# A change to a kernel

A Trainium2 kernel in raw Bass. Each change is traced through the code before it is run; then its result is given, and at the end why.

## The inputs

From the reference program:

~~~python
kernel_name = 'mk_prb_d1_jaxref_r8_83dc16'
~~~

The reference program's inputs, by name, type and shape:

~~~text
L0_attn_hidden_states: float32 [4, 1024, 256]
L0_attn_w_q: float32 [256, 256]
L0_attn_w_k: float32 [256, 256]
L0_attn_w_v: float32 [256, 256]
L0_attn_w_o: float32 [256, 256]
L0_attn_eg_w1: float32 [64, 256]
L0_attn_eg_b1: float32 [64]
L0_attn_eg_w2: float32 [1, 64]
L0_attn_eg_b2: float32 [1]
L0_attn_memory_gate: float32 [16]
L0_attn_fine_memories: float32 [4, 16, 16, 16]
L0_attn_fine_memory_norms: float32 [4, 16, 16]
L0_ffn_gate_weight: float32 [8, 256]
L0_ffn_w_gate: float32 [8, 176, 256]
L0_ffn_w_up: float32 [8, 176, 256]
L0_ffn_w_down: float32 [8, 256, 176]
L0_ffn_sw_gate: float32 [352, 256]
L0_ffn_sw_up: float32 [352, 256]
L0_ffn_sw_down: float32 [256, 352]
~~~

## The kernel

This version passes the check below. Parts that the changes do not touch are left out, as marked.

~~~python
import numpy as np
import concourse.bass as bass
from concourse import mybir
from contextlib import ExitStack
F32 = mybir.dt.float32
F32R = mybir.dt.float32r
BF16 = mybir.dt.bfloat16
I32 = mybir.dt.int32
ALU = mybir.AluOpType
ACT = mybir.ActivationFunctionType
AX = mybir.AxisListType
P = 128
B, SEQ, H = 4, 1024, 256
T = B * SEQ
NTA = T // P
NT = SEQ // P
NS = 2
ST = SEQ // NS
TS = ST // P
KC = H // P
NH, HD, NM = 16, 16, 4
HH = NH // KC
HE = HD + 1
E, F, FS = 8, 176, 352
TOP = 2
FC = F // 2
G1 = H // 4
EPS = 1e-6
LN_EPS = 1e-5
NP = NH // 2
PP = NP // KC
# ... lines 32 to 34 left out
WN = CC + 2 * (NM + 1)
BP = 512 // WN
NB3 = -(-NP // BP)
SF = (P, P, FS - 2 * P)
# ... lines 39 to 44 stand in the diff
WQKV = KC * 3 * H
W_PIECE, Q_PIECE = WUP // B, WQKV // B
D_PIECE = E * 2 * H // B
def places(nc, scope):
    def sb(name, shape, dt=F32):
        return scope.enter_context(nc.sbuf_tensor(name, shape, dt))
    def bank(name):
        return scope.enter_context(nc.psum_tensor(name, [P, 512], F32))
    def sem(name):
        return scope.enter_context(nc.semaphore(name))
# ... lines 55 to 59 left out
def chain(eng, done, before=0):
    links = [0]
    def link(ins):
        links[0] += 1
# ... lines 64 to 70 stand in the diff
        x_in = [sb(f"x_in{u}", [P, NT, H]) for u in range(2)]
        xn = [sb(f"xn{u}", [P, NT, H]) for u in range(2)]
# ... lines 73 to 75 left out
        sd = [sb(f"sd{i}", [P, len(SF), H], F32R) for i in range(2)]
        stage_w = sb("stage_w", [P, W_PIECE + Q_PIECE])
        stage_d = sb("stage_d", [FC, D_PIECE])
# ... lines 79 to 86 stand in the diff
        ln_eps, half_neg, neg = sb("ln_eps", [P, NT]), sb("half_neg", [P, NT]), sb("neg", [P, NT])
        varp, rstd, shift = sb("varp", [P, NT]), sb("rstd", [P, NT]), sb("shift", [P, NT])
        logit = sb("logit", [P, NT, E])
        r_b, r_c = sb("r_b", [P, NT, E]), sb("r_c", [P, NT, E])
        r_s = sb("r_s", [P, TOP, NT, E])
        r_m = sb("r_m", [P, 4, NT])
        mask = sb("mask", [P, NT + 1, E], BF16)
# ... lines 94 to 105 stand in the diff
            taken[buffer] += size
            return part if m is None else part.rearrange("p (n m) -> p n m", m=m)
# ... lines 108 to 111 left out
        blk_first, blk_e, start = (carve("w", NI) for _ in range(3))
# ... lines 113 to 116 left out
        exs = silu[:, 0, 0:TOP * NTA * E].rearrange("p (k t e) -> p k t e", k=TOP, e=E)
        moved = hf[:, 0, 0:TOP * NTA * E].rearrange("p (t e) -> p t e", e=E)
        ps_a = [bank(f"t_a{i}") for i in range(2)]
        ps_g = [bank(f"t_g{i}") for i in range(2)]
        ps_u = [bank(f"t_u{i}") for i in range(2)]
# ... lines 122 to 130 stand in the diff
        s_g, s_u, s_silu, s_gu, s_hh, s_hl, s_y, s_base = (
            sem("t_g"), sem("t_u"), sem("t_silu"), sem("t_gu"), sem("t_hh"), sem("t_hl"), sem("t_y"),
            sem("t_base"))
        s_lgT, s_lg, s_mask, s_pre, s_pos, s_slot = (
            sem("t_lgT"), sem("t_lg"), sem("t_mask"), sem("t_pre"), sem("t_pos"), sem("t_slot"))
        s_tab, s_exp = sem("t_tab"), sem("t_exp")
        s_wh, s_wl, s_dve, s_pool = sem("t_wh"), sem("t_wl"), sem("t_dve"), sem("t_pool")
        POOL_LINKS = 3
        NB = NS * len(SF)
        per_batch = [
            (s_stage, 48), (s_bst[0], 16), (s_bst[1], 16), (s_mv, 1),
# ... lines 142 to 148 stand in the diff
        st_g = flat[0][:, 0:n_g].rearrange("p (k n) -> p k n", k=KC)
        st_u = flat[0][:, n_g:n_g + n_u].rearrange("p (k n) -> p k n", k=KC)
        st_d = flat[1][:, 0:len(SF) * H].rearrange("p (f n) -> p f n", f=len(SF))
# ... lines 152 to 161 left out
        def _(sp):
            def tokens(u, index):
                sp.dma_start(x_in[u][:, :, :], x_tok[bass.ds(index, 1), :, :, :]
                             .rearrange("b p t c -> p (b t) c")).then_inc(s_x[u], 16)
            sp.wait_ge(s_x[0], 16)
            tokens(0, 0)
            sp.dma_start(st_g, d["sg_t"].rearrange("(k p) n -> p k n", p=P)).then_inc(s_sw, 16)
            sp.dma_start(st_u, d["su_t"].rearrange("(k p) n -> p k n", p=P)).then_inc(s_sw, 16)
# ... lines 170 to 181 stand in the diff
                                 ).then_inc(s_stage, 16)
                    sp.dma_start(stage_w[:, W_PIECE:], d["w_qkv"][:, bass.ds((b - 2) * Q_PIECE, Q_PIECE)]
                                 ).then_inc(s_stage, 16)
                    sp.dma_start(stage_d[:, :], d["wd_all"][:, bass.ds((b - 2) * D_PIECE, D_PIECE)]
                                 ).then_inc(s_stage, 16)
                    sp.wait_ge(s_xn, b * NT + NT)
                    sp.dma_start(xn_d[bass.ds(b - 2, 1), :, :, :].rearrange("b p t c -> p (b t) c"),
                                 xn[u][:, :, :]).then_inc(s_xst[u], 16)
# ... lines 190 to 200 stand in the diff
        @block.tensor
        def _(pe):
            pe.wait_ge(s_pro, 1)
# ... lines 204 to 209 stand in the diff
                    for s in range(NS):
                        pe.wait_ge(s_xn, b * NT + (s + 1) * TS)
                        for kc in range(KC):
                            if s:
                                pe.wait_ge(s_xl, b * NS * KC + kc + 1)
                            else:
                                pe.wait_ge(s_lg, b * NS)
                            for j in range(TS):
                                mm = pe.transpose(ps_a[kc][:, j * P:(j + 1) * P],
                                                  xn[u][:, s * TS + j, kc * P:(kc + 1) * P],
                                                  c["ident"][:, :])
                            mm.then_inc(s_xT, 1)
                    def hidden(k):
# ... lines 223 to 225 left out
                        if k % len(SF) == 0:
                            pe.wait_ge(s_xl, b * NS * KC + (s + 1) * KC)
                        pe.wait_ge(s_silu, b * NB + k - 1)
                        if k == 0:
                            pe.wait_ge(s_pos, b)
                        for kc in range(KC):
                            mm = three(pe, ps_g[k % 2][0:rows, :],
                                       [sg[i][:, kc, f * P:f * P + rows] for i in range(2)],
                                       [xT[i][:, kc, sup] for i in range(2)], kc == 0, kc == KC - 1)
                        mm.then_inc(s_g, 1)
                        rows = SF[f]
                        pe.wait_ge(s_gu, b * NB + k - 1)
                        for kc in range(KC):
                            mm = three(pe, ps_u[k % 2][0:rows, :],
                                       [su[i][:, kc, f * P:f * P + rows] for i in range(2)],
                                       [xT[i][:, kc, sup] for i in range(2)], kc == 0, kc == KC - 1)
                        mm.then_inc(s_u, 1)
                    def logits(s):
                        pe.wait_ge(s_silu, b * NB + s * len(SF) + 1)
                        pe.wait_ge(s_xl, b * NS * KC + KC + s + 1)
                        if s:
# ... lines 247 to 253 stand in the diff
                    def down(s):
                        pe.wait_ge(s_hl, b * NB + (s + 1) * len(SF))
# ... lines 256 to 261 stand in the diff
                                           [sd[i][0:SF[f], f, :] for i in range(2)],
                                           f == 0, f == len(SF) - 1)
                            if j % 2:
                                mm.then_inc(s_y, 1)
                    hidden(0)
# ... lines 267 to 274 stand in the diff
                    down(1)
                    pe.wait_ge(s_mask, b + 1)
                    pe.wait_ge(s_silu, b * NB + NB)
                    pe.matmul(ps_g[0][:, 0:(NT + 1) * E], before_bf[:, :],
                              mask[:, :, :], start=True, stop=False)
                    for i in range(NT):
                        mm = pe.matmul(ps_g[0][:, (i + 1) * E:(NT + 1) * E], ones_bf[:, :],
# ... lines 282 to 287 stand in the diff
                act.dma_start(to, source).then_inc(c["s_load"], 16)
# ... lines 289 to 293 left out
            def normed(b, u, stored):
                act.wait_ge(s_rstd, b + 1)
                act.wait_ge(s_xst[u], stored)
# ... lines 297 to 301 left out
            with act.Fori(0, B // 2) as it:
                for u in range(2):
                    b = it * 2 + (2 + u)
                    for s in range(NS):
                        for kc in range(KC):
                            act.wait_ge(s_xT, b * NS * KC + s * KC + kc + 1)
                            act.activation(xT[0][:, kc, s * ST:(s + 1) * ST], ps_a[kc][:, :],
                                           ACT.Copy).then_inc(s_xh, 1)
                    def silu_of(k):
                        s, f = k // len(SF), SF_ORDER[k % len(SF)]
                        act.wait_ge(s_g, b * NB + k + 1)
                        act.wait_ge(s_gu, b * NB + k - 1)
# ... lines 314 to 320 stand in the diff
                        s, f = k // len(SF), SF_ORDER[k % len(SF)]
                        act.wait_ge(s_gu, b * NB + k + 1)
                        act.wait_ge(s_y, b * 2 * NS + 2 * s)
                        act.activation(hT[0][0:SF[f], f, :], hf[0:SF[f], k % 2, :], ACT.Copy).then_inc(s_hh, 1)
                    def logits_out(s):
                        act.wait_ge(s_lgT, b * NS + s + 1)
                        act.wait_ge(s_slot, b)
# ... lines 328 to 338 left out
                    act.wait_ge(s_stage, b * 48 + 48)
                    for part, st, size in pieces:
                        act.activation(w[part][0][:, bass.ds((b - 2) * size, size)], st, ACT.Copy).then_inc(s_wh, 1)
# ... lines 342 to 347 left out
                    normed(b + 1, 1 - u, (it + 1 + u) * 16)
            act.wait_ge(s_slot, B + 2)
            act.wait_ge(s_wl, (B + 2) * 3)
# ... lines 351 to 357 stand in the diff
            dve.memset(ln_eps[:, :], LN_EPS)
            dve.memset(neg[:, :], -1.0)
            dve.memset(half_neg[:, :], -0.5).then_inc(s_neg, 1)
            def norm_stats(b, u, loaded):
                dve.wait_ge(s_x[u], loaded)
                dve.wait_ge(s_xn, b * NT)
                for t in range(NT):
                    ins = dve.bn_stats(stats[:, t, :], x_in[u][:, t, :])
                ins.then_inc(s_st, 1)
                dve.wait_ge(s_st, b + 1)
                dve.memset(tick[:, :], 0.0)
                for t in range(NT):
                    ins = dve.bn_aggr(meanvar[:, t, :], stats[:, t, :])
                ins.then_inc(s_mv, 1)
            norm_stats(2, 0, 32)
            dve.wait_ge(c["s_load"], c["n_load"] * 16)
            dve.tensor_copy(before_bf[:, :], c["before"][:, :]).then_inc(s_pro, 1)
# ... lines 375 to 380 stand in the diff
                    link, links = chain(dve, s_dve, b * TOKEN_LINKS)
                    for s in range(NS):
                        for kc in range(KC):
                            sup = slice(s * ST, (s + 1) * ST)
                            dve.wait_ge(s_xh, b * NS * KC + s * KC + kc + 1)
                            dve.tensor_tensor(xT[1][:, kc, sup], ps_a[kc][:, :],
                                              xT[0][:, kc, sup].bitcast(F32), ALU.subtract).then_inc(s_xl, 1)
                    def rows_of(k):
                        f = SF_ORDER[k % len(SF)]
                        dve.wait_ge(s_silu, b * NB + k + 1)
                        dve.wait_ge(s_u, b * NB + k + 1)
                        dve.wait_ge(s_hl, b * NB + k - 1)
                        dve.tensor_tensor(hf[0:SF[f], k % 2, :], ps_u[k % 2][0:SF[f], :],
                                          silu[0:SF[f], k % 2, :], ALU.mult).then_inc(s_gu, 1)
                    def low(k):
                        f = SF_ORDER[k % len(SF)]
                        dve.wait_ge(s_hh, b * NB + k + 1)
                        dve.tensor_tensor(hT[1][0:SF[f], f, :], hf[0:SF[f], k % 2, :],
                                          hT[0][0:SF[f], f, :].bitcast(F32), ALU.subtract).then_inc(s_hl, 1)
# ... lines 400 to 417 stand in the diff
                        dve.tensor_tensor(w[part][1][:, at], st, w[part][0][:, at].bitcast(F32),
                                          ALU.subtract).then_inc(s_wl, 1)
                    low(4)
                    rows_of(5)
                    low(5)
# ... lines 423 to 454 left out
                    link(dve.tensor_tensor(pos[:, :, :], pos[:, :, :],
                                           c["region"][:, :].unsqueeze(1).broadcast_to([P, NT, E]), ALU.add))
                    dve.tensor_tensor(r_b[:, :, :], r_s[:, 0, :, :], pos[:, :, :], ALU.mult)
                    link(dve.tensor_tensor(r_c[:, :, :], r_s[:, 1, :, :], pos[:, :, :], ALU.mult))
                    dve.tensor_reduce(slot_f[:, 0, :], r_b[:, :, :], AX.X, ALU.add)
                    link(dve.tensor_reduce(slot_f[:, 1, :], r_c[:, :, :], AX.X, ALU.add))
# ... lines 461 to 475 stand in the diff
            link(dve.tensor_copy(count_i[:, :], count_f[:, :]))
            link(dve.tensor_scalar(count_i[:, :], count_i[:, :], 7, None, ALU.logical_shift_right))
# ... lines 478 to 487 left out
            link(dve.tensor_tensor(tmp[:, :, :], oh[:, :, :], per_block(first[:, 0:E]), ALU.mult))
            link(dve.tensor_reduce(blk_first[:, :], tmp[:, :, :], AX.X, ALU.add))
# ... lines 490 to 497 stand in the diff
            digit = [e_f[:, j:j + (passes - 1) * UNROLL + 1:UNROLL] for j in range(UNROLL + 2)]
            link(dve.tensor_copy(pack[:, :], digit[UNROLL + 1]))
            for j in reversed(range(UNROLL + 1)):
# ... lines 501 to 506 stand in the diff
                                   shift_e[:, :].unsqueeze(1).broadcast_to([P, TOP * NTA, E]), ALU.mult))
# ... lines 508 to 510 left out
            link(dve.tensor_scalar(moved_s[:, :], moved_s[:, :], float(2 * P), None, ALU.add))
# ... lines 512 to 523 left out
        def _(pool):
# ... lines 525 to 528 left out
            pool.wait_ge(s_neg, 1)
            def scale_and_shift(b):
                link, links = chain(pool, s_pool, b * POOL_LINKS)
                pool.wait_ge(s_mv, b + 1)
                link(pool.tensor_tensor(varp[:, :], meanvar[:, :, 1], ln_eps[:, :], ALU.add))
# ... lines 534 to 555 stand in the diff
        sb, bank, sem = places(nc, scope)
        xg = [sb(f"xg{i}", [P, H]) for i in range(UNROLL)]
        g_i = [sb(f"g_i{i}", [P, 1], I32) for i in range(UNROLL)]
        xb = [[sb(f"xb{q}{i}", [P, KC, P], F32R) for i in range(2)] for q in range(2)]
        silu = [sb(f"silu2{q}", [P, F]) for q in range(2)]
# ... lines 561 to 566 left out
        ps_y = [bank(f"e_y{q}") for q in range(2)]
        s_tab, s_init = sem("e_tab"), sem("e_init")
# ... lines 569 to 602 stand in the diff
            sp.wait_ge(s_y, SLOTS + 3)
            sp.dma_start(grouped_y[SLOTS:SLOTS + 1, :, :].rearrange("i p c -> p (i c)"), y_sb[0][:, :]
# ... lines 605 to 612 stand in the diff
                for kc in range(KC):
                    mm = pe.transpose(ps_x[q][:, kc * P:(kc + 1) * P], xg[j_buf][:, kc * P:(kc + 1) * P],
                                      c["ident"][:, :])
                mm.then_inc(s_xT, 1)
            pe.wait_ge(s_init, 1)
            for j in range(2):
                pe.wait_ge(s_ga[j], 16)
                transposed(j, j)
            def down(at_dn, n, q):
                pe.wait_ge(s_hl, n - 1)
                pe.wait_ge(s_y, n - 3)
                for f in range(2):
                    cols = bass.ds(at_dn + f * H, H)
                    mm = three(pe, ps_y[q][:, 0:H], [hb[q][i][:, f, :] for i in range(2)],
                               [w["wd"][i][:, cols] for i in range(2)], f == 0, f == 1)
                mm.then_inc(s_dn, 1)
            with pe.Fori(0, SLOTS // UNROLL) as it:
# ... lines 630 to 633 left out
                at = [columns(-2), columns(-1), columns(0)]
                for u in range(UNROLL):
# ... lines 636 to 638 left out
                    pe.wait_ge(s_xl, n + 1)
                    pe.wait_ge(s_h, n - 1)
                    for kc in range(KC):
                        cols = bass.ds(at_up + kc * E * 2 * F, 2 * F)
                        mm = three(pe, ps_up[q][:, 0:2 * F], [xb[q][i][:, kc, :] for i in range(2)],
# ... lines 644 to 651 left out
                    for f in range(2):
                        mm = pe.transpose(ps_h[o][0:FC, f * P:(f + 1) * P], h_sb[o][:, f * FC:(f + 1) * FC],
                                          c["ident"][:, :])
                    mm.then_inc(s_hT, 1)
            word = pe.value_load(c["pack"][0:1, SLOTS // UNROLL:SLOTS // UNROLL + 1],
                                 min_val=0, max_val=E ** (UNROLL + 2) - 1)
# ... lines 658 to 680 left out
        def _(dve):
# ... lines 682 to 684 left out
            for i in range(2):
                ins = (dve.tensor_scalar(hb[0][i][:, :, :], c["ident"][0:FC, :].unsqueeze(1).broadcast_to([FC, 2, P]),
                                       0.0, None, ALU.mult))
            ins.then_inc(s_init, 1)
            for j in range(2):
                dve.wait_ge(s_xh, 5 + j)
                dve.tensor_tensor(xb[j][1][:, :, :], ps_x[j][:, 0:H].rearrange("p (k n) -> p k n", k=KC),
                                  xb[j][0][:, :, :].bitcast(F32), ALU.subtract).then_inc(s_xl, 1)
            def result(n, q, stored):
                dve.wait_ge(s_dn, n - 1)
                dve.wait_ge(s_yst[q], stored)
                dve.tensor_copy(y_sb[q][:, :], ps_y[q][:, 0:H]).then_inc(s_y, 1)
            with dve.Fori(0, SLOTS // UNROLL) as it:
                for u in range(UNROLL):
                    n = it * UNROLL + (u + 4)
                    q, o = u % 2, (u - 1) % 2
                    dve.wait_ge(s_silu, n + 1)
                    dve.wait_ge(s_hT, n - 1)
                    dve.tensor_tensor(h_sb[q][:, :], ps_up[q][:, F:2 * F], silu[q][:, :],
                                      ALU.mult).then_inc(s_h, 1)
                    dve.wait_ge(s_xh, n + 3)
                    dve.tensor_tensor(xb[q][1][:, :, :], ps_x[q][:, 0:H].rearrange("p (k n) -> p k n", k=KC),
                                      xb[q][0][:, :, :].bitcast(F32), ALU.subtract).then_inc(s_xl, 1)
# ... lines 708 to 711 left out
            result(SLOTS + 4, 0, SLOTS * 8 + 16)
        @block.gpsimd
        def _(pool):
            for signal, count in start_at:
# ... lines 716 to 724 stand in the diff
                                        bass.IndirectOffsetOnAxis(ap=g_i[buf][:, :], axis=0)
                                        ).then_inc(s_ga[buf], 16)
# ... lines 727 to 738 stand in the diff
    fill = {t: [] for t in range(NT)}
# ... lines 740 to 777 left out
NR = 8
RING = [x for x in ATT_ORDER if x[0] not in ("weights", "split", "fine")]
TURN = {use: n for n, use in enumerate(RING)}
def attention_phase(nc, d, c, w):
    with ExitStack() as scope:
        sb, bank_, sem = places(nc, scope)
        x_in = c["x_in"]
# ... lines 785 to 813 left out
        prod, part = sb("prod", [P, NP, NM, 2 * HD]), sb("part", [P, NP, 2, 2 * HD])
# ... lines 815 to 827 left out
        s_dve, s_pool = sem("a_dve"), sem("a_pool")
        s_tick, s_qtot = sem("a_tick"), sem("a_qtot")
        s_ga = [sem(f"a_ga{i}") for i in range(4)]
        s_x = c["s_x"]
# ... lines 832 to 837 left out
        s_xh, s_xl, s_v = sem("a_xh"), sem("a_xl"), sem("a_v")
        s_elu, s_elu_used, s_sq, s_sk = sem("a_elu"), sem("a_elu_used"), sem("a_sq"), sem("a_sk")
        s_ph, s_pl, s_st = ({what: sem(f"a_{n}_{what}") for what in ("q", "k")} for n in ("ph", "pl", "st"))
        s_first = {what: sem(f"a_first_{what}") for what in ("q", "k")}
        s_with = sem("a_with")
        s_mem, s_zero = sem("a_mem"), sem("a_zero")
# ... lines 844 to 849 left out
        DVE_LINKS, POOL_LINKS = 78, 25
# ... lines 851 to 885 left out
        def use_bank(pe, b, item, items):
# ... lines 887 to 893 left out
            for k, bb in before:
# ... lines 895 to 897 left out
                at = read_count(bb + off, name, m, j)
# ... lines 899 to 924 left out
        def _(sp):
            def fetch(b):
                sp.dma_start(x_in[:, :, :], x_src[bass.ds(b - 1, 1), :, :, :].rearrange("b p t c -> p (b t) c")
                             ).then_inc(s_x, 16)
# ... lines 929 to 963 left out
        def _(pe):
            pe.wait_ge(s_ones, 1)
            for m in range(KC):
                mm = pe.matmul(ring[NR - 1][:, 0:NM], ones[:, :], c["norms"][:, m, :],
# ... lines 968 to 970 left out
            def walk(b, items):
                for item in items:
# ... lines 973 to 978 left out
                    if what == "xT":
                        pe.wait_ge(s_x, bb * 16 + 16)
                        for i in range(TS):
                            mm = pe.transpose(ps[:, i * P:(i + 1) * P],
                                              x_in[:, n * TS + i, j * P:(j + 1) * P], c["ident"][:, :])
                    elif what in ("q", "k"):
                        pe.wait_ge(s_xl, bb * NS * KC + (n + 1) * KC)
                        for kc in range(KC):
                            at = kc * 3 * H + (what == "k") * H + j * P
                            mm = three(pe, ps[:, :], [w["wqkv"][i][:, at:at + P] for i in range(2)],
# ... lines 989 to 1133 left out
        def _(dve):
# ... lines 1135 to 1177 left out
            def walk(b, items):
                link, links = chain(dve, s_dve, b * DVE_LINKS)
                for what, off, n, j in items:
# ... lines 1181 to 1200 left out
                    elif what in ("q", "k"):
# ... lines 1202 to 1216 left out
                        if (what, n, j) == ("q", NS - 1, KC - 1):
                            dve.tensor_tensor(qtot[:, :], qsum[:, :, 0], qsum[:, :, 1], ALU.add).then_inc(s_qtot, 1)
                            dve.wait_ge(s_qtot, bb + 1)
                            for m in range(KC):
                                ins = dve.tensor_scalar(qmean[:, m, :], ones[:, :], qtot[:, m:m + 1], 1.0 / SEQ,
# ... lines 1222 to 1291 left out
                    elif what == "state":
# ... lines 1293 to 1298 left out
                        ins = dve.tensor_tensor(kv[:, :, :].rearrange("p k (h e) -> p k h e", e=HE),
# ... lines 1300 to 1309 left out
                    elif what == "fine":
                        if j == 0:
                            dve.wait_ge(s_att, b * NT + t)
                        half = slice(j * PP, (j + 1) * PP)
# ... lines 1314 to 1324 left out
        def _(pool):
# ... lines 1326 to 1336 left out
            def walk(b, items):
# ... lines 1338 to 1345 left out
                def fetch(t):
                    pool.wait_ge(s_tick, b * NT + t)
                    pool.tensor_tensor(tick_a[:, :], c["lane"][:, :], c["lane"][:, :],
                                       ALU.add).then_inc(s_tick, 1)
                    for k in range(TOP):
                        pool.indirect_dma_start(
                            yg[t % 4][:, k, :], None, d["grouped_y"],
                            bass.IndirectOffsetOnAxis(ap=from_b[:, k, t:t + 1], axis=0)).then_inc(s_ga[t % 4], 16)
# ... lines 1354 to 1374 left out
                assert links[0] == POOL_LINKS, links[0]
            over_batches(pool, walk)
def build(nc, d):
    with ExitStack() as scope:
# ... lines 1379 to 1387 stand in the diff
                loads.append((t[:, :, :], d[name].rearrange("(k p) n -> p k n", p=P)))
# ... lines 1389 to 1391 left out
        c["from"], c["cw"] = sb("from_row", [P, TOP, NTA], I32), sb("cw", [P, TOP, NTA])
        c["x_in"], c["s_x"] = sb("xn_in", [P, NT, H]), sem("a_x")
        w = {"wqkv": [sb(f"wqkv{i}", [P, WQKV], F32R) for i in range(2)]}
        with ExitStack() as experts:
# ... lines 1396 to 1401 stand in the diff
            tokens_phase(nc, d, c, w)
            experts_phase(nc, d, c, w)
        attention_phase(nc, d, c, w)
def kernel(**inputs):
# ... lines 1406 to 1408 left out
    part = np.arange(P)
# ... lines 1410 to 1416 left out
    arrays = {
# ... lines 1418 to 1436 left out
        "causal": np.triu(np.ones((P, P), np.float32)),
        "hi_of": np.stack([(part // 64 == k) & (part // HD % 4 < 2) for k in range(2)], 1).astype(np.float32),
        "lo_of": np.stack([(part // 64 == k) & (part // HD % 4 == 2) for k in range(2)], 1).astype(np.float32),
        "same_head": (part[:, None] // HD == np.arange(HH)[None, :]).astype(np.float32),
# ... lines 1441 to 1454 stand in the diff
    build(nc, d)
    r = _run(nc, [{"in_" + k: v for k, v in arrays.items()}], core_ids=[0])
    return r.results[0]["out"].reshape(B, SEQ, H)
~~~

## The check

Each version is built for the chip and then run in the instruction-level simulator with its race detector on. The run must end, and the outputs must be finite and agree with the reference within bounds. A version can fail by a data race, a semaphore race, a deadlock, NaN or inf, wrong values, a read of memory that it has not written, or a refusal by the build. The simulator fills memory that was never written with NaN and refuses most reads of bytes that still belong to an earlier tile. The race detector takes semaphore waits and drains, with what follows from them, as order. Queue order serves between TensorE's matmuls and transposes, except in the row-tile case below; on another engine it does not order a compute instruction's write after an earlier compute instruction's read, whatever the distance. It also counts as data races, when nothing orders them, two engines on one PSUM bank and 32-partition quadrant, reads included; two matmuls from different row tiles of one tiling mode into one bank and quadrant; and two Pool instructions in which different Q7 cores both read or both write the same 16 partitions, the cores being counted from each operand's start partition. A wait on an engine's compute instruction covers its earlier compute instructions. Most reads of SBUF or PSUM bytes last written under another tensor's name are refused, padding included.

## Change 1, to the kernel above

~~~diff
--- before.py
+++ after.py
@@ -39,6 +39,8 @@
 SF_ORDER = (2, 0, 1)
 NBLK = TOP * T // P + E - 1
 UNROLL = 4
+COLS = E * T // P
+HALF = TOP * NT // 2
 SLOTS = -(-(NBLK + 1) // UNROLL) * UNROLL
 NI = SLOTS + 8
 WUP = KC * E * 2 * F
@@ -64,7 +66,7 @@
         ins.then_inc(done, 1)
         eng.wait_ge(done, before + links[0])
     return link, links
-TOKEN_LINKS = 15
+TOKEN_LINKS = 17
 def tokens_phase(nc, d, c, w):
     with ExitStack() as scope:
         sb, bank, sem = places(nc, scope)
@@ -79,8 +81,7 @@
         silu = sb("silu1", [P, 2, ST])
         hf = sb("hf", [P, 2, ST])
         hT = [sb(f"hT{i}", [P, len(SF), ST], F32R) for i in range(2)]
-        base_sb = c["x_in"][:, :, :].rearrange("p (s t) c -> p s t c", s=NS)
-        logitT = sb("logitT", [P, ST])
+        base_sb = [t[:, :, :].rearrange("p (s t) c -> p s t c", s=NS) for t in x_in]
         stats = sb("stats", [P, NT, 6])
         meanvar = sb("meanvar", [P, NT, 2])
         tick, tick_p, tick_s = sb("tick", [P, 1]), sb("tick_p", [P, 1]), sb("tick_s1", [P, 1])
@@ -94,12 +95,16 @@
         ones_bf, before_bf = sb("ones_bf", [P, P], BF16), sb("before_bf", [P, P], BF16)
         pos = sb("pos", [P, NT, E])
         slot_f = sb("slot_f", [P, TOP, NT])
-        number = [sb(f"number{u}", [P, NT], I32) for u in range(2)]
-        zeros = sb("zeros", [P, E * T // P], I32)
-        slot_i = [sb(f"slot_i{u}", [P, TOP, NT], I32) for u in range(2)]
+        tile_b = sb("tile_b", [P, NT])
+        slot_i = sb("slot_i", [P, TOP * NT], I32)
+        slot_col, slot_row = sb("slot_col", [P, TOP * NT], I32), sb("slot_row", [P, TOP * NT], I32)
+        at_col, at_row = sb("at_col", [P, TOP * NT]), sb("at_row", [P, TOP * NT])
+        spare = c["x_in"][:, :, :].rearrange("p t c -> p (t c)").bitcast(BF16)
+        in_row = spare[:, 0:HALF * 2 * P].rearrange("p (i r n) -> p i r n", i=HALF, r=2)
+        in_col = spare[:, HALF * 2 * P:HALF * (2 * P + COLS)].rearrange("p (i n) -> p i n", i=HALF)
         count_i = sb("count_i", [P, E], I32)
         taken = {"x": 0, "w": 0}
-        old = {"x": x_in[1][:, :, :].rearrange("p t n -> p (t n)"), "w": stage_w[:, :]}
+        old = {"x": xn[1][:, :, :].rearrange("p t n -> p (t n)"), "w": stage_w[:, :]}
         def carve(buffer, n, m=None):
             size = n * (m or 1)
             part = old[buffer][:, taken[buffer]:taken[buffer] + size]
@@ -122,9 +127,9 @@
         ps_y = [bank(f"t_y{i}") for i in range(2)]
         s_const, s_sw, s_swh, s_swl, s_pro = (
             sem("t_const"), sem("t_sw"), sem("t_swh"), sem("t_swl"), sem("t_pro"))
-        s_stage, s_tick, s_zero, s_listed, s_neg = (
-            sem("t_stage"), sem("t_tick"), sem("t_zero"), sem("t_listed"), sem("t_neg"))
-        s_x, s_xst, s_sc = ([sem(f"t_{n}{u}") for u in range(2)] for n in ("x", "xst", "sc"))
+        s_stage, s_tick, s_neg = sem("t_stage"), sem("t_tick"), sem("t_neg")
+        s_hot, s_put, s_list = sem("t_hot"), sem("t_put"), sem("t_list")
+        s_x, s_xst = ([sem(f"t_{n}{u}") for u in range(2)] for n in ("x", "xst"))
         s_bst = [sem(f"t_bst{s}") for s in range(NS)]
         s_st, s_mv, s_rstd, s_xn = sem("t_st"), sem("t_mv"), sem("t_rstd"), sem("t_xn")
         s_xT, s_xh, s_xl = sem("t_xT"), sem("t_xh"), sem("t_xl")
@@ -142,7 +147,7 @@
             (s_rstd, 1), (s_xn, NT), (s_xT, NS * KC), (s_xh, NS * KC), (s_xl, NS * KC), (s_g, NB),
             (s_u, NB), (s_silu, NB), (s_gu, NB), (s_hh, NB), (s_hl, NB), (s_y, 2 * NS), (s_base, 2 * NS),
             (s_lgT, NS), (s_lg, NS), (s_mask, 1), (s_pre, 1), (s_pos, 1), (s_slot, 1), (s_wh, 3),
-            (s_wl, 3), (s_st, 1), (s_tick, 1), (s_dve, TOKEN_LINKS), (s_pool, POOL_LINKS)]
+            (s_wl, 3), (s_st, 1), (s_tick, 2), (s_hot, 2), (s_put, 2), (s_list, 2), (s_dve, TOKEN_LINKS), (s_pool, POOL_LINKS)]
         per_pass = [(s[u], n) for s, n in ((s_x, 16), (s_xst, 16)) for u in range(2)]
         flat = [xn[u][:, :, :].rearrange("p t n -> p (t n)") for u in range(2)]
         n_g, n_u = KC * (FS + E), KC * FS
@@ -170,12 +175,11 @@
             sp.dma_start(st_d[:, 0:2, :], d["sd_t"][0:2 * P, :].rearrange("(f p) n -> p f n", p=P)
                          ).then_inc(s_sw, 16)
             sp.dma_start(st_d[0:SF[2], 2, :], d["sd_t"][2 * P:FS, :]).then_inc(s_sw, 16)
-            sp.wait_ge(s_zero, 1)
-            sp.dma_start(d["lists"].rearrange("(p n) c -> p (n c)", p=P), zeros[:, :]).then_inc(s_listed, 16)
             with sp.Fori(0, B // 2) as it:
                 for u in range(2):
                     b = it * 2 + (2 + u)
-                    sp.wait_ge(s_base, b * 2 * NS)
+                    for s in range(NS):
+                        sp.wait_ge(s_bst[s], b * 16)
                     tokens(1 - u, (b - 1) % B)
                     sp.wait_ge(s_wl, b * 3)
                     sp.dma_start(stage_w[:, 0:W_PIECE], d["w_up"][:, bass.ds((b - 2) * W_PIECE, W_PIECE)]
@@ -190,11 +194,10 @@
                     for s in range(NS):
                         sp.wait_ge(s_base, b * 2 * NS + 2 * (s + 1))
                         sp.dma_start(base_d[bass.ds((b - 2) * NS + s, 1), :, :, :]
-                                     .rearrange("s p t c -> p (s t) c"), base_sb[:, s, :, :]
+                                     .rearrange("s p t c -> p (s t) c"), base_sb[u][:, s, :, :]
                                      ).then_inc(s_bst[s], 16)
             for u in range(2):
                 sp.wait_ge(s_xst[u], (B // 2 + 1) * 16)
-                sp.wait_ge(s_sc[u], B // 2 * 16 * TOP * NT)
             for s in range(NS):
                 sp.wait_ge(s_bst[s], (B + 2) * 16)
             sp.wait_ge(c["s_load"], c["n_load"] * 16)
@@ -204,6 +207,13 @@
             pe.wait_ge(s_swl, len(shared))
             pe.wait_ge(s_swh, len(shared))
             pe.wait_ge(c["s_load"], c["n_load"] * 16)
+            def put(b, half):
+                pe.wait_ge(s_hot, b * 2 + half + 1)
+                for i in range(HALF):
+                    for part in range(2):
+                        mm = pe.matmul(ps_y[half][:, 0:COLS], in_row[:, i, part, :], in_col[:, i, :],
+                                       start=(i == 0 and part == 0), stop=(i == HALF - 1 and part == 1))
+                mm.then_inc(s_put, 1)
             with pe.Fori(0, B // 2) as it:
                 for u in range(2):
                     b = it * 2 + (2 + u)
@@ -247,7 +257,7 @@
                             pe.wait_ge(s_lg, b * NS + s)
                         for j in range(TS):
                             mm = pe.matmul(ps_a[s][:, j * E:(j + 1) * E],
-                                           logitT[SF[2]:SF[2] + E, j * P:(j + 1) * P],
+                                           silu[SF[2]:SF[2] + E, s, j * P:(j + 1) * P],
                                            c["ident"][SF[2]:SF[2] + E, SF[2]:SF[2] + E],
                                            start=True, stop=True)
                         mm.then_inc(s_lgT, 1)
@@ -256,6 +266,8 @@
                         for j in range(TS):
                             if j % 2 == 0:
                                 pe.wait_ge(s_base, b * 2 * NS + 2 * s + j // 2 - 1)
+                                if s == 0:
+                                    pe.wait_ge(s_list, (b - 1) * 2 + j // 2 + 1)
                             for f in range(len(SF)):
                                 mm = three(pe, ps_y[j // 2][:, (j % 2) * H:(j % 2 + 1) * H],
                                            [hT[i][0:SF[f], f, j * P:(j + 1) * P] for i in range(2)],
@@ -267,8 +279,10 @@
                     hidden(1)
                     logits(0)
                     hidden(2)
+                    put(b - 1, 0)
                     hidden(3)
                     hidden(4)
+                    put(b - 1, 1)
                     logits(1)
                     down(0)
                     hidden(5)
@@ -282,6 +296,9 @@
                                        mask[:, i, :].unsqueeze(1).broadcast_to([P, NT - i, E]),
                                        start=False, stop=(i == NT - 1))
                     mm.then_inc(s_pre, 1)
+            pe.wait_ge(s_base, (B + 2) * 2 * NS)
+            for half in range(2):
+                put(B + 1, half)
         @block.scalar
         def _(act):
             for to, source in c["loads"]:
@@ -314,7 +331,7 @@
                         ins = act.activation(silu[0:SF[f], k % 2, :], ps_g[k % 2][0:SF[f], :], ACT.Silu)
                         if f == 2:
                             act.wait_ge(s_lgT, b * NS + s)
-                            ins = act.activation(logitT[SF[2]:SF[2] + E, :],
+                            ins = act.activation(silu[SF[2]:SF[2] + E, k % 2, :],
                                                  ps_g[k % 2][SF[2]:SF[2] + E, :], ACT.Copy)
                         ins.then_inc(s_silu, 1)
                     def high(k):
@@ -351,7 +368,7 @@
             act.activation(ex[:, :, :], c["dist"][:, :, :], ACT.Exp).then_inc(s_exp, 1)
         @block.vector
         def _(dve):
-            dve.memset(zeros[:, :], 0).then_inc(s_zero, 1)
+            dve.memset(c["lists"][:, :], 0)
             dve.memset(ones_bf[:, :], 1.0)
             dve.memset(mask[:, NT, :], 0.0)
             dve.memset(c["run"][:, :], 0.0)
@@ -375,6 +392,10 @@
             for n, (st, parts) in enumerate(shared):
                 dve.wait_ge(s_swh, n + 1)
                 dve.tensor_tensor(parts[1], st, parts[0].bitcast(F32), ALU.subtract).then_inc(s_swl, 1)
+            def listed(b, half):
+                dve.wait_ge(s_put, b * 2 + half + 1)
+                dve.wait_ge(s_list, b * 2 + half)
+                dve.tensor_tensor(c["lists"][:, :], ps_y[half][:, 0:COLS], c["lists"][:, :], ALU.add).then_inc(s_list, 1)
             with dve.Fori(0, B // 2) as it:
                 for u in range(2):
                     b = it * 2 + (2 + u)
@@ -400,18 +421,22 @@
                     def residual(s):
                         for j in range(2):
                             dve.wait_ge(s_y, b * 2 * NS + 2 * s + j + 1)
-                            dve.wait_ge(s_bst[s], b * 16)
                             t = s * TS + 2 * j
-                            dve.tensor_tensor(base_sb[:, s, 2 * j:2 * j + 2, :],
+                            dve.tensor_tensor(base_sb[u][:, s, 2 * j:2 * j + 2, :],
                                               ps_y[j][:, :].rearrange("p (t n) -> p t n", n=H),
                                               x_in[u][:, t:t + 2, :], ALU.add).then_inc(s_base, 1)
                     rows_of(0)
                     rows_of(1)
                     low(0)
+                    rows_of(2)
+                    low(1)
                     norm_stats(b + 1, 1 - u, it * 16 + (32 + 16 * u))
-                    for k in range(2, 5):
-                        rows_of(k)
-                        low(k - 1)
+                    listed(b - 1, 0)
+                    rows_of(3)
+                    low(2)
+                    rows_of(4)
+                    low(3)
+                    listed(b - 1, 1)
                     for n, (part, st, size) in enumerate(pieces):
                         at = bass.ds((b - 2) * size, size)
                         dve.wait_ge(s_wh, b * 3 + n + 1)
@@ -461,15 +486,20 @@
                     dve.tensor_copy(c["slots"][:, :, bass.ds((b - 2) * NT, NT)], slot_f[:, :, :])
                     for k in range(TOP):
                         dve.tensor_copy(c["picks"][:, k, bass.ds((b - 2) * NT, NT), :], r_s[:, k, :, :])
-                    dve.wait_ge(s_sc[u], it * 16 * TOP * NT)
-                    dve.tensor_copy(number[u][:, :], c["number"][:, bass.ds((b - 2) * NT, NT)])
-                    dve.tensor_copy(slot_i[u][:, :, :], slot_f[:, :, :]).then_inc(s_slot, 1)
+                    link(dve.tensor_copy(slot_i[:, :], slot_f[:, :, :].rearrange("p k t -> p (k t)")))
+                    dve.tensor_scalar(slot_col[:, :], slot_i[:, :], 7, None, ALU.logical_shift_right)
+                    link(dve.tensor_scalar(slot_row[:, :], slot_i[:, :], P - 1, None, ALU.bitwise_and))
+                    dve.wait_ge(s_hot, b * 2)
+                    dve.tensor_copy(tile_b[:, :], c["tile_at"][:, bass.ds((b - 2) * NT, NT)])
+                    dve.tensor_copy(at_col[:, :], slot_col[:, :])
+                    dve.tensor_copy(at_row[:, :], slot_row[:, :]).then_inc(s_slot, 1)
                     assert links[0] == TOKEN_LINKS, links[0]
             link, links = chain(dve, s_tab)
             dve.wait_ge(s_slot, B + 2)
             dve.wait_ge(s_base, (B + 2) * 2 * NS)
             dve.wait_ge(s_wl, (B + 2) * 3)
             dve.wait_ge(s_hl, (B + 2) * NB)
+            dve.wait_ge(s_xst[1], (B // 2 + 1) * 16)
             def per_block(x):
                 return x.unsqueeze(1).broadcast_to([P, NI, E])
             link(dve.tensor_scalar(count_f[:, :], c["run"][:, :], float(P - 1), None, ALU.add))
@@ -490,8 +520,7 @@
             link(dve.tensor_reduce(blk_e[:, :], ge[:, :, :], AX.X, ALU.add))
             link(dve.tensor_scalar(blk_e[:, :], blk_e[:, :], -1.0, None, ALU.add))
             link(dve.tensor_tensor(start[:, :], blk[:, :], blk_first[:, :], ALU.subtract))
-            link(dve.tensor_scalar(start[:, :], start[:, :], float(P), None, ALU.mult))
-            link(dve.scalar_tensor_tensor(start[:, :], blk_e[:, :], float(T), start[:, :], ALU.mult, ALU.add))
+            link(dve.scalar_tensor_tensor(start[:, :], blk_e[:, :], float(T // P), start[:, :], ALU.mult, ALU.add))
             link(dve.memset(e_f[:, 0:2], 0.0))
             link(dve.tensor_copy(e_f[:, 2:NI + 2], blk_e[:, :]))
             passes = NI // UNROLL
@@ -501,6 +530,9 @@
                 link(dve.scalar_tensor_tensor(pack[:, :], pack[:, :], float(E), digit[j], ALU.mult, ALU.add))
             link(dve.tensor_copy(c["pack"][:, :], pack[:, :]))
             link(dve.tensor_copy(c["start"][:, :], start[:, :]))
+            listed(B + 1, 0)
+            listed(B + 1, 1)
+            dve.wait_ge(s_list, (B + 2) * 2)
             link(dve.scalar_tensor_tensor(shift_e[:, :], first[:, 0:E], float(P), c["region"][:, :],
                                           ALU.mult, ALU.subtract))
             link(dve.tensor_tensor(moved[:, :, :], c["picks"][:, :, :, :].rearrange("p k t e -> p (k t) e"),
@@ -534,22 +566,27 @@
                 link(pool.tensor_tensor(rstd[:, :], varp[:, :], half_neg[:, :], ALU.pow))
                 link(pool.tensor_tensor(shift[:, :], meanvar[:, :, 0], neg[:, :], ALU.mult))
                 pool.tensor_tensor(shift[:, :], shift[:, :], rstd[:, :], ALU.mult).then_inc(s_rstd, 1)
+            def one_hot(b, half):
+                pool.wait_ge(s_put, b * 2 + half)
+                pool.wait_ge(s_tick, b * 2 + half)
+                pool.tensor_tensor(tick_p[:, :], c["lane"][:, :], c["lane"][:, :], ALU.add).then_inc(s_tick, 1)
+                for i in range(HALF):
+                    n = half * HALF + i
+                    for part, value in enumerate((c["lane"][:, 0:1], tile_b[:, i:i + 1])):
+                        pool.tensor_scalar(in_row[:, i, part, :], c["iota"][:, 0:P], at_row[:, n:n + 1], value,
+                                           ALU.is_equal, ALU.mult)
+                    ins = pool.tensor_scalar(in_col[:, i, :], c["iota"][:, :], at_col[:, n:n + 1], None,
+                                             ALU.is_equal)
+                ins.then_inc(s_hot, 1)
             scale_and_shift(2)
-            pool.wait_ge(s_listed, 16)
             with pool.Fori(0, B // 2) as it:
                 for u in range(2):
                     b = it * 2 + (2 + u)
                     scale_and_shift(b + 1)
                     pool.wait_ge(s_slot, b + 1)
                     pool.wait_ge(c["s_load"], c["n_load"] * 16)
-                    pool.wait_ge(s_tick, b)
-                    pool.tensor_tensor(tick_p[:, :], c["lane"][:, :], c["lane"][:, :],
-                                       ALU.add).then_inc(s_tick, 1)
-                    for t in range(NT):
-                        for k in range(TOP):
-                            pool.indirect_dma_start(
-                                d["lists"], bass.IndirectOffsetOnAxis(ap=slot_i[u][:, k, t:t + 1], axis=0),
-                                number[u][:, t:t + 1], None).then_inc(s_sc[u], 16)
+                    for half in range(2):
+                        one_hot(b, half)
 TABLE_LINKS = 0
 def experts_phase(nc, d, c, w):
     with ExitStack() as scope:
@@ -569,34 +606,23 @@
         tick_s = sb("tick_s", [P, 1])
         tick_e = sb("tick_e", [P, 1])
         s_ga = [sem(f"e_ga{i}") for i in range(UNROLL)]
-        s_tick = sem("e_tick")
-        s_gi = [sem(f"e_gi{i}") for i in range(UNROLL)]
+        s_tick, s_gi = sem("e_tick"), sem("e_gi")
         s_xT, s_xh, s_xl = sem("e_xT"), sem("e_xh"), sem("e_xl")
         s_up, s_silu, s_h, s_hT, s_hh, s_hl = (
             sem("e_up"), sem("e_silu"), sem("e_h"), sem("e_hT"), sem("e_hh"), sem("e_hl"))
         s_dn, s_y, s_yst = sem("e_dn"), sem("e_y"), [sem(f"e_yst{q}") for q in range(2)]
-        start_at = [(s_tick, 4), (s_xT, 4), (s_xh, 4), (s_xl, 4), (s_up, 4), (s_silu, 4), (s_h, 4),
+        start_at = [(s_tick, 4), (s_gi, 4), (s_xT, 4), (s_xh, 4), (s_xl, 4), (s_up, 4), (s_silu, 4), (s_h, 4),
                     (s_hT, 3), (s_hh, 3), (s_hl, 3), (s_dn, 2), (s_y, 2)]
         grouped_y = d["grouped_y"].rearrange("(i p) c -> i p c", p=P)
         block = scope.enter_context(nc.Block())
         @block.sync
         def _(sp):
-            def numbers(j, buf):
-                at = sp.value_load(c["start"][0:1, j], min_val=0, max_val=E * T - P)
-                sp.dma_start(g_i[buf][:, :], d["lists"][bass.ds(at, P), :]).then_inc(s_gi[buf], 16)
-            for j in range(UNROLL):
-                numbers(slice(j, j + 1), j)
-            for j in range(UNROLL, UNROLL + 2):
-                sp.wait_ge(s_ga[j % UNROLL], 16)
-                numbers(slice(j, j + 1), j % UNROLL)
             sp.dma_start(c["x_in"][:, :, :], d["xn"][0:NT * P, :].rearrange("(t p) c -> p t c", p=P)
                          ).then_inc(c["s_x"], 16)
             with sp.Fori(0, SLOTS // UNROLL) as it:
                 for u in range(UNROLL):
                     n = it * UNROLL + (u + 4)
                     q = u % 2
-                    sp.wait_ge(s_ga[(u + 2) % UNROLL], it * 16 + (16 if u < 2 else 32))
-                    numbers(bass.ds(n + 2, 1), (u + 2) % UNROLL)
                     sp.wait_ge(s_y, n - 1)
                     sp.dma_start(grouped_y[bass.ds(n - 4, 1), :, :].rearrange("i p c -> p (i c)"),
                                  y_sb[q][:, :]).then_inc(s_yst[q], 16)
@@ -605,8 +631,6 @@
                          ).then_inc(s_yst[0], 16)
             for q in range(2):
                 sp.wait_ge(s_yst[q], 16 + 8 * SLOTS + (16 if q == 0 else 0))
-            for i in range(UNROLL):
-                sp.wait_ge(s_gi[i], 16 * (SLOTS // UNROLL + 1 + (i < 2)))
         @block.tensor
         def _(pe):
             def transposed(j_buf, q):
@@ -716,9 +740,11 @@
                 pool.sem_inc(signal, count)
             for signal in s_yst:
                 pool.sem_inc(signal, 16)
-            def fetch(buf, seen, loaded):
-                pool.wait_ge(s_gi[buf], loaded)
+            def fetch(j, buf, seen):
+                at = pool.value_load(c["start"][0:1, j], min_val=0, max_val=COLS - 1)
                 pool.wait_ge(s_tick, seen - 1)
+                pool.tensor_copy(g_i[buf][:, :], c["lists"][:, bass.ds(at, 1)]).then_inc(s_gi, 1)
+                pool.wait_ge(s_gi, seen)
                 pool.tensor_tensor(tick_e[:, :], c["lane"][:, :], c["lane"][:, :],
                                    ALU.add).then_inc(s_tick, 1)
                 pool.indirect_dma_start(xg[buf][:, :], None, d["xn"],
@@ -727,12 +753,12 @@
             for j in range(UNROLL + 1):
                 if j == UNROLL:
                     pool.wait_ge(s_xT, 5)
-                fetch(j % UNROLL, 5 + j, 16 + 16 * (j // UNROLL))
+                fetch(slice(j, j + 1), j % UNROLL, 5 + j)
             with pool.Fori(0, SLOTS // UNROLL) as it:
                 for u in range(UNROLL):
                     n = it * UNROLL + (u + 4)
                     pool.wait_ge(s_xT, n + 2)
-                    fetch((u + 1) % UNROLL, n + 6, it * 16 + (32 if u < UNROLL - 1 else 48))
+                    fetch(bass.ds(n + 1, 1), (u + 1) % UNROLL, n + 6)
             for i in range(UNROLL):
                 pool.wait_ge(s_ga[i], 16 * (SLOTS // UNROLL + 1 + (i < 1)))
 def attention_order():
@@ -1379,9 +1405,8 @@
         sb, _, sem = places(nc, scope)
         c = {name: sb(name, list(shape)) for name, shape in (
             ("ident", (P, P)), ("before", (P, P)), ("causal", (P, P)), ("same_head", (P, HH)), ("hi_of", (P, 2)), ("lo_of", (P, 2)), ("rank_e", (P, E)), ("region", (P, E)), ("blk_row", (P, NI)),
-            ("lane", (P, 1)), ("wo", (P, KC, H)), ("w1", (P, KC, G1)), ("b1", (G1, 1)), ("w2", (G1, 1)),
+            ("lane", (P, 1)), ("tile_at", (P, NTA)), ("iota", (P, COLS)), ("wo", (P, KC, H)), ("w1", (P, KC, G1)), ("b1", (G1, 1)), ("w2", (G1, 1)),
             ("b2", (P, 1)), ("gate", (P, NH)), ("norms", (P, KC, NM)))}
-        c["number"] = sb("number", [P, NTA], I32)
         loads = []
         for name, t in c.items():
             if len(t.shape) == 3:
@@ -1396,6 +1421,7 @@
             sb, _, _ = places(nc, experts)
             c["picks"], c["dist"] = sb("picks", [P, TOP, NTA, E]), sb("dist", [P, NTA, E])
             c["slots"], c["run"] = sb("slots", [P, TOP, NTA]), sb("run", [P, E])
+            c["lists"] = sb("lists", [P, COLS], I32)
             c["start"], c["pack"] = sb("start_i", [P, NI], I32), sb("pack_i", [P, NI // UNROLL], I32)
             w["wb"] = [sb(f"wb{i}", [P, WUP], F32R) for i in range(2)]
             w["wd"] = [sb(f"wd{i}", [FC, E * 2 * H], F32R) for i in range(2)]
@@ -1441,14 +1467,14 @@
         "rank_e": np.broadcast_to(np.arange(E, 0, -1).astype(np.float32), (P, E)),
         "region": np.broadcast_to((np.arange(E) * T).astype(np.float32), (P, E)),
         "blk_row": np.broadcast_to(np.arange(NI).astype(np.float32), (P, NI)),
-        "number": (np.arange(NTA)[None, :] * P + part[:, None]).astype(np.int32),
+        "tile_at": np.broadcast_to((np.arange(NTA) * P).astype(np.float32), (P, NTA)),
+        "iota": np.broadcast_to(np.arange(COLS).astype(np.float32), (P, COLS)),
         "lane": part.astype(np.float32).reshape(P, 1),
     }
     nc = _bacc.Bacc("TRN2", target_bir_lowering=False, num_devices=1)
     arrays = {k: np.ascontiguousarray(v) for k, v in arrays.items()}
     d = {k: nc.dram_tensor("in_" + k, v.shape, mybir.dt.from_np(v.dtype), kind="ExternalInput").ap()
          for k, v in arrays.items()}
-    d["lists"] = nc.dram_tensor("d_lists", (E * T, 1), I32, kind="Internal").ap()
     for name, rows in (("xn", T), ("base", T), ("grouped_y", (SLOTS + 1) * P)):
         d[name] = nc.dram_tensor("d_" + name, (rows, H), F32, kind="Internal").ap()
     d["out"] = nc.dram_tensor("out", (T, H), F32, kind="ExternalOutput").ap()
~~~

### Trace

**1. Hunks in order.**
- Constants: COLS = 8·4096/128 = 256, HALF = 2·8/2 = 8; TOKEN_LINKS goes from 15 to 17.
- `base_sb` moves from `c["x_in"]` to views of `x_in[u]`; `logitT` goes.
- `spare`, `in_row` and `in_col` become bf16 views of `c["x_in"]`; `old["x"]` moves to `xn[1]`.
- Semaphores: s_zero, s_listed and s_sc go; s_hot, s_put and s_list come, each with 2 per batch in `per_batch`; s_tick becomes 2.
- SP: the zero-store of lists and its waits go; `tokens` waits on s_bst.
- PE: `put` into `ps_y[half]`, called for b-1 in the loop and for B+1 after it; logits read `silu` rows 96 to 103; `down` waits on s_list.
- ACT: the logits copy goes to `silu`.
- DVE: memset of `c["lists"]`; `listed`; `norm_stats` moves behind `low(1)`; slot split into column and row; table start values change.
- Pool: `one_hot` replaces the indirect stores.
- Experts: `g_i` is copied from `c["lists"]` by Pool instead of loaded by DMA.
- build and kernel: constants `tile_at` and `iota`, SBUF `lists`; DRAM `lists` goes.

**2. Size of the views.** `c["x_in"]` is [P, 8, 256] fp32, or 8192 bytes per partition, or 4096 bf16. `in_row` takes 8·2·128 = 2048 and `in_col` takes 8·256 = 2048. The sum is exactly 4096, so the views fit.

**3. Numbers.** Lane is 0 to 127 and tile_at is at most 31·128 = 3968, a five-bit value times 128. Both are exact in bf16. With half = k and i = t, `tile_b[:, i:i+1]` is the right tile. `put` accumulates one group of 16 matmuls, opened by `i == 0 and part == 0`. Each slot is hit once, so lane plus tile is the token number. The arithmetic holds.

**4. Logits in `silu`.** Rows 96 to 103 are written at k = 0 (half 0) and k = 3 (half 1). `silu_of(2)` writes 128 rows of half 0. It waits for s_g of hidden(2), which PE issues after `logits(0)`; matmuls complete in program order, as the Trainium skill's TensorE page states. For half 1, hidden(5) follows `logits(1)` in the same way. `rows_of` on f = 2 reads rows 0 to 95 only. Those lines close it.

**5. In-place residual.** `base_sb[u]` and `x_in[u]` are the same bytes at the same indices: s·TS + 2j covers t to t+1. The next `tokens(1 - u, ...)` waits for both s_bst at b·16, so the store of batch b-1 from `x_in[1-u]` has been read. Closed.

**6. Start values of the semaphores.** The lines that add them are left out, but the waits fix them. At b = 2, ACT waits `s_stage, b * 48 + 48` = 144 and SP adds 48 before it, so the start is 96 = 2·48. SP's end wait for s_bst is (4+2)·16 = 96 = 32 + 4·16. `s_tick` must be 4 at `one_hot(2, 0)`, which waits for 4. The rule for `per_batch` is therefore 2·n. The new entries `(s_hot, 2), (s_put, 2), (s_list, 2)` then start at 4.

**7. First trip of `put`.** At b = 2, PE issues hidden(2) and then `put(b - 1, 0)` = put(1, 0). It waits `s_hot, b * 2 + half + 1` = 3. With s_hot at 4 this passes at once. Even if s_hot started lower, no `one_hot` for batch 1 exists: the Pool loop starts at b = 2 and would raise s_hot only after `s_slot` reaches 3.

Can Pool's one_hot(2, 0) come before it by another route? It waits `s_slot, b + 1` = 3. DVE raises that at the end of trip 2, after work on s_pos and the routing, which depends on PE's `s_pre` matmuls, issued after `down(1)`. PE reaches put(1, 0) long before. No schedule puts the writer first.

**8. Who has written `in_row` and `in_col` by then?** The only writers of these names are the `tensor_scalar` lines in `one_hot`. The bytes belong to `c["x_in"]` ("xn_in"). It is added to `c` after the `loads` loop, so no load fills it. Its former writer in this phase, `residual` through `base_sb`, now goes to `x_in[u]`. The DVE prologue in the diff memsets `c["lists"]`, `ones_bf`, `mask` and `c["run"]`, not these views. The load of `c["x_in"]` from `d["xn"]` is in the experts phase. Pool's lines 525 to 528 are not printed, but they are unchanged and cannot name the new views. The sixteen matmuls of put(1, 0) therefore read SBUF bytes that nothing has written, and the NaN fill goes into `ps_y[0]`.

**9. Does `listed` see it, and in what order?** `listed(1, 0)` at b = 2 waits `s_put, b * 2 + half + 1` = 3. With a start of 4 it passes with no put done. After put(b, half), s_put is 2b + half + 3, while the wait is for 2b + half + 1: two puts too few. DVE's read of `ps_y[0]` is thus not ordered after put(1, 0) by s_put. `rows_of(2)` waits s_u of hidden(2), which comes before the put in PE order and so does not cover it. This is also a data race and a PSUM bank conflict.

The totals say the same: ten puts take 4 to 14, while the last `listed(B + 1, 1)` waits for 12. The s_list wait of 12 is likewise short of its total of 14.

**10. Which comes first?** put(1, 0) is issued right behind hidden(2). DVE must still take silu(2), the multiply, low(1) and norm_stats(3) before `listed(1, 0)`. The unwritten read is earlier and certain on every schedule.

**11. Remaining places.** `lists` is all written by the DVE memset before any `listed`. In experts, `g_i` is written by `tensor_copy` with a wait on `s_gi` at `seen` before the gather: start 4, first wait 5. Reuse of `g_i[buf]` is behind s_xT, which follows the gather's s_ga. `start` drops both factors of P, giving a column e·32 + block, which matches slot >> 7. No further fault appears there.

**12. Weighing.** The first trip runs `put` for a batch that does not exist, on views with no writer. The forecast is a failure by a read of never-written SBUF in put(1, 0), which could also be named by its NaN. Behind it stands the race between `put` and `listed` caused by s_put starting two too high.

Verdict before the run: it reads memory that it has not written, or goes out of bounds (chance of passing: 4 in 100).

### Result

The version read memory that it had not written, or went out of bounds.

~~~text
RuntimeError: Attempt to read data for sbuf tensor xn_in (id: 27) accessed memory that's uninitialized
~~~

## Trying a fix

Steps 7 to 9 found it: `xn_in` in the message is the tensor under `in_row` and `in_col`, read by put(1, 0). The empty first round needs zeros there, and `s_put` and `s_list` must start at 2, not 4, so that `listed` follows it.

~~~diff
--- before.py
+++ after.py
@@ -148,5 +148,5 @@
             (s_u, NB), (s_silu, NB), (s_gu, NB), (s_hh, NB), (s_hl, NB), (s_y, 2 * NS), (s_base, 2 * NS),
             (s_lgT, NS), (s_lg, NS), (s_mask, 1), (s_pre, 1), (s_pos, 1), (s_slot, 1), (s_wh, 3),
-            (s_wl, 3), (s_st, 1), (s_tick, 2), (s_hot, 2), (s_put, 2), (s_list, 2), (s_dve, TOKEN_LINKS), (s_pool, POOL_LINKS)]
+            (s_wl, 3), (s_st, 1), (s_tick, 2), (s_hot, 2), (s_put, 1), (s_list, 1), (s_dve, TOKEN_LINKS), (s_pool, POOL_LINKS)]
         per_pass = [(s[u], n) for s, n in ((s_x, 16), (s_xst, 16)) for u in range(2)]
         flat = [xn[u][:, :, :].rearrange("p t n -> p (t n)") for u in range(2)]
@@ -370,4 +370,5 @@
         def _(dve):
             dve.memset(c["lists"][:, :], 0)
+            dve.memset(c["x_in"][:, :, :], 0.0)
             dve.memset(ones_bf[:, :], 1.0)
             dve.memset(mask[:, NT, :], 0.0)
~~~

The memset precedes the increments of `s_pro` and `s_neg`, for which PE and Pool wait. The empty puts add zeros and raise `s_put` from 2 to 4; `one_hot(2, 0)` waits for that 4. Ten puts and ten additions end at 12, as the last waits ask. The main risk is the left-out start rule, inferred as twice each count; a hidden race elsewhere in this large change is the other. Chance of passing: 82 in 100.

The patched version deadlocked.

~~~text
DeadlockException: Deadlock detected!
simulate(): machine quiescent with 42 timeline(s) still parked — deadlock:
  core 0 I-1292: parked on SemWait { wait: SyncWait { sync_type: semaphore, id: 130, ant_name: Some("t_hh"), wait_mode: sem_ge_reg, wait_value: None, wait_reg: Some("DVE_tmp_1277") }, receive_overhead_ns: 7 }
  core 0 I-1294: parked on DeviceAcquire { device: Engine { engine: DVE, component: WAIT_STAGE }, role: OTHER, parts: DeviceParts { mask: 65535, mode: 0 } }
  core 0 I-1913: parked on SemWait { wait: SyncWait { sync_type: semaphore, id: 139, ant_name: Some("t_slot"), wait_mode: sem_ge_reg, wait_value: None, wait_reg: Some("Pool_tmp_1896") }, receive_overhead_ns: 8 }
  core 0 I-420: parked on DeviceAcquire { device: Engine { engine: PE, component: WAIT_STAGE }, role: OTHER, parts: DeviceParts { mask: 65535, mode: 0 } }
[cut]
~~~

### A second try, on top of the first

The unwritten read is gone; a deadlock now shows. The cut message has DVE parked on `t_hh`, the wait of `low(k)`, without a count. The code closes a cycle at `low(3)`: it needs ACT's `high(3)`, which waits for `s_y` at `b * 2 * NS + 2`, hence for all of `down(0)`. At j = 2 `down(0)` waits for `s_list` at `(b - 1) * 2 + 2`, which only `listed(b - 1, 1)` supplies, and the change placed that behind `low(3)` on DVE. Pool's wait for `t_slot` is a consequence. The addition must precede `low(3)`. Between `rows_of(4)` and `low(3)` it needs only put(b-1, 1), issued behind `hidden(4)`. The wait in `down` must stay, since it guards `ps_y[1]`.

~~~diff
--- before.py
+++ after.py
@@ -437,6 +437,6 @@
                     low(2)
                     rows_of(4)
+                    listed(b - 1, 1)
                     low(3)
-                    listed(b - 1, 1)
                     for n, (part, st, size) in enumerate(pieces):
                         at = bass.ds((b - 2) * size, size)
~~~

`hidden(4)` needs `s_gu` only up to `rows_of(2)`, and `down(0)` needs `s_hl` only up to `low(2)`, both earlier on DVE, so the cycle opens. `listed(b - 1, 0)` closes no such cycle, as `low(0)` to `low(2)` need only the previous batch's `s_y`. Semaphore counts and link totals stay. The order of the left-out ACT calls and a race not reached so far remain as risks. Chance of passing: 83 in 100.

The patched version passed the check.

The pass confirms three parts together: zeros for the empty round, starts at 2, and the addition before `low(3)`. No run tested the starts alone, and nothing was run on a chip. The patch cures the faults and keeps the change; `low(3)` now waits behind that addition. The second try's "needs only put(b-1, 1)" is false: `listed` also waits for `s_list`, met by `listed(b - 1, 0)` earlier on DVE. The start rule remains an inference from left-out lines.

## Why change 1 failed

Rule, from the check: most reads of never-written bytes are refused, a matmul's as here among them, even when the round that reads them serves no batch. Before the change Pool's indirect stores served their own batch, behind `s_slot`.

`one_hot(2, 0)` comes behind `low(5)`, whose `hidden(5)` PE issues after both empty puts, so it cannot be the first writer. The memset can, since a later DVE instruction raises `s_pro`.

Second rule, from the deadlock: an engine must not place an increment behind a wait that needs it. The `s_list` start of 4 would have let `down(0)` pass its waits early; the right start of 2 closed the cycle.

A run on a chip could go wrong too: the code can add the product of stale bytes to `c["lists"]`, which supplies the gather rows.

The trace in hindsight. The forecast was right. Steps 7 and 8 decided it. One clause of step 8 is false: no NaN went into `ps_y[0]`, because the simulator refused the read itself. Recounted: `s_put` runs 4 to 14 over ten puts against a last wait of 12; 5 after put(1, 0) against 3; the two views need 4096 bf16, all that `xn_in` holds. Step 7 leans on left-out routing lines, though the printed `low(5)` closes the same order; step 8 leans on unprinted Pool lines. The first message settles the unwritten read only. The race of step 9 was never reported by a run; the patched version removes it by the new `s_put` start. The trace did not notice that the high `s_list` start hides the `low(3)` cycle, which the first try's run then showed as a deadlock.

To carry over. When a software-pipelined stage runs for batch b-1, trace the first trip: check that its semaphores start where the waits of the dummy trip expect, and that the operands of the dummy trip have a writer. After correcting a start value, recheck the waits it was letting through for cycles.
